# Linear attention block feeding a gated linear attention layer with expert routing

A Trainium2 kernel in raw Bass, and a series of changes to it. Each change is traced through the code, then its result is given.

Each engine runs its own instruction stream over two batches, and semaphores alone order the engines. In each batch a first phase walks 8 groups of 4 tiles of 128 rows to accumulate the attention context, and a second phase walks 32 tiles through `step`. A step works on the front of tile n and the back of tile n - 1, while `x1`, `xb`, `qb` and `ob` each have two slots chosen by the parity of the tile. Waits written with `cur(n)`, which is n + 2, and `prev(n)`, which is n + 1, belong to semaphores that start with one credit, while waits for a plain n + 1 count writes from zero. The SP queue loads `xb` and `qb` and stores most of the `ob` tiles, and the ACT queue stores the last two of each batch.

## The inputs

The reference program's inputs, by name, type and shape:

~~~text
L0_attn_x: float32 [2, 4096, 512]
L0_attn_w_qkv: float32 [1536, 512]
L0_attn_w_proj: float32 [512, 512]
L0_attn_b_proj: float32 [512]
L0_ffn_Wq: float32 [512, 512]
L0_ffn_Wk: float32 [512, 512]
L0_ffn_Wv: float32 [512, 512]
L0_ffn_Wqa: float32 [512, 64]
L0_ffn_Wqb: float32 [64, 512]
L0_ffn_Wka: float32 [512, 64]
L0_ffn_Wkb: float32 [64, 512]
L0_ffn_Wg1a: float32 [512, 16]
L0_ffn_Wg1b: float32 [16, 512]
L0_ffn_bg1: float32 [512]
L0_ffn_Wg2a: float32 [512, 16]
L0_ffn_Wg2b: float32 [16, 512]
L0_ffn_bg2: float32 [512]
L0_ffn_We: float32 [512, 4]
L0_ffn_Wga: float32 [512, 64]
L0_ffn_Wgb: float32 [64, 512]
L0_ffn_norm_w: float32 [64]
L0_ffn_Wo: float32 [512, 512]
~~~

## The kernel

This version passes the check below. Parts that the changes do not touch are left out, as marked.

~~~python
import concourse.bass as bass
from concourse import mybir
from contextlib import ExitStack
BATCH, SEQ, C = 2, 4096, 512
P = 128
KT = C // P
TILES = SEQ // P
GT = 4
GROUPS = TILES // GT
H1, D1 = 16, 32
H2, D2 = 8, 64
PAIRS = H2 // 2
NEXP = 4
REGION = 12804
PATHS = 1 + NEXP
LORA, GLR = 64, 16
ROW_G, ROW_ONE = LORA, LORA + 2 * GLR
HALF = P // 2
NORMALIZER = 16.0
EPS = 1e-5
EPS_Z = 1.1920928955078125e-07
W_SCALE = 64.0
LS_SCALE = 16.0
S_SCALE = 8.0
REGION2 = 13056
ACT_SET_LN_EXP = 6
CONSTS = {}
# ... lines 28 to 33 left out
N_CONSTS = _at
L_COLS = 2 * P + NEXP
def sandwich_kernel(nc, x_d, wqkv_d, wproj_d, bproj_d, wb_d, wl_d, ws_d, wo_d, nw_d, consts_d, out_d):
    f32, f16 = mybir.dt.float32, mybir.dt.float16
    ALU = mybir.AluOpType
    ACT = mybir.ActivationFunctionType
    X = mybir.AxisListType.X
    q_d = nc.dram_tensor("q_cols", [BATCH * TILES, P, KT * P], f32, kind="Internal").ap()
# ... lines 42 to 46 left out
    with ExitStack() as ctx:
        def sb(name, *shape, dt=f32):
            return ctx.enter_context(nc.sbuf_tensor(name, [P, *shape], dt))
# ... lines 50 to 60 left out
        def const(name):
            a, b = CONSTS[name]
            return cst[:, a:b]
# ... lines 64 to 67 left out
        CTXW = P + 1
# ... lines 69 to 73 left out
        def cut(*shape, own=0, dt=f32):
            n = 1
            for k in shape:
                n *= k
            words = n // 2 if dt == f16 else n
            a = (region, region2)[own][:, cursor[own]:cursor[own] + words]
            cursor[own] += words
            if dt == f16:
                a = a.bitcast(f16)
            if len(shape) == 1:
                return a
            names = "abcd"[:len(shape)]
            return a.rearrange(f"p ({' '.join(names)}) -> p {' '.join(names)}", **dict(zip(names, shape)))
        xn4 = cut(2, GT, C, dt=f16)
        xT4 = cut(2, 2, KT, GT * P, dt=f16)
        q4 = cut(GT, KT, P)
        kk, vv = cut(C), cut(KT, CTXW)
        xf4 = cut(GT, C)
        ctx_sum, ctx_blk = cut(KT, CTXW), cut(KT, P)
        assert cursor[0] <= REGION, cursor
        cursor[0] = GT * C
        w_in = cut(KT, 3 * C)
        cursor[0] = 0
        y, xn = cut(C), cut(2, C, dt=f16)
        xnf = y
        xnT, qz = cut(2, KT, P, dt=f16), cut(KT, P)
        logit_s, lowf = cut(4), cut(2, P)
        low = cut(4, P, dt=f16)
        gch = cut(3 * C)
        logsig = cut(3, C)
        ls16 = gch[:, 0:2 * C].bitcast(f16).rearrange("p (x a b) -> p x a b", x=2, a=2)
        v, vm = cut(C), cut(NEXP, C)
        ep1, em1, ep2, em2 = cut(C), cut(C), cut(C), cut(C)
        q1g, k1g, q2g, k2g = ep1, em1, ep2, em2
        kd = cut(C)
        q1T, k1T, q2T, k2T = cut(PAIRS, P), cut(PAIRS, P), cut(PAIRS, P), cut(PAIRS, P)
        assert cursor[0] <= REGION, cursor
        qm = cut(NEXP, PAIRS, P, own=1)
        am1, am2 = cut(2, PAIRS, P, own=1), cut(2, PAIRS, P, own=1)
        state = cut(PAIRS, PATHS, P, own=1)
        carry = cut(PAIRS, PATHS, D2, own=1)
        sil, x1 = cut(2, C, own=1), cut(2, C, own=1)
        loaded_at = cursor[1]
        xb, qb, ob = cut(2, C, own=1), cut(2, KT, P, own=1), cut(2, C, own=1)
        assert cursor[1] <= REGION2, cursor
        cursor[1] = loaded_at
# ... lines 120 to 145 left out
        psum = ctx.enter_context(nc.psum_tensor("psum", [P, 8, 512], f32))
# ... lines 147 to 149 left out
        def S(name):
            if name not in sems:
                sems[name] = ctx.enter_context(nc.semaphore(name))
            return sems[name]
        CREDITS = {
# ... lines 155 to 169 left out
        def cur(n):
            return n + 2
        def prev(n):
            return n + 1
        def loads(n, p):
            return (n - p) * 8 + 16
        def wait_alone(eng, sem, value):
            eng.wait_ge(sem, value)
            eng.nop(nofuse=True)
        def whole(ap):
            return ap.rearrange("p a b -> p (a b)")
        def batches(eng):
            return eng.Fori(0, BATCH)
        block = ctx.enter_context(nc.Block())
        @block.sync
        def _(sp):
            def load_group(g):
                sp.dma_start(x4, x_g[bass.ds(g, 1), :, :, :].rearrange("a p t c -> (a p) t c")).then_inc(S("x4_in"), 16)
            def store_q(g):
                wait_alone(sp, S("q_read"), g * KT + KT + 1)
                for t in range(GT):
                    sp.dma_start(q_g[bass.ds(g, 1), t, :, :].rearrange("a p c -> (a p) c"),
                                 q4[:, t, :, :].rearrange("p a b -> p (a b)")).then_inc(S("q4_out"), 16)
            def load(j, p):
                sp.dma_start(xb[:, p, :], x_p[bass.ds(j, 1), p, :, :].rearrange("a p c -> (a p) c")).then_inc(S(f"xb{p}_in"), 16)
                sp.dma_start(qb[:, p, :, :].rearrange("p a b -> p (a b)"),
                             q_p[bass.ds(j, 1), p, :, :].rearrange("a p c -> (a p) c")).then_inc(S(f"qb{p}_in"), 16)
            def store(j, p):
                wait_alone(sp, S("out_ok"), cur(j * 2 + p))
                sp.dma_start(out_p[bass.ds(j, 1), p, :, :].rearrange("a p c -> (a p) c"), ob[:, p, :]).then_inc(S(f"out{p}"), 16)
# ... lines 200 to 204 left out
            with batches(sp) as b:
                g0 = b * GROUPS
                wait_alone(sp, S("x1_ok"), b * TILES + 1)
                wait_alone(sp, S("qz_ok"), b * TILES + 1)
                load_group(g0)
                with sp.Fori(b * GROUPS, b * GROUPS + GROUPS - 1) as g:
# ... lines 211 to 219 left out
                with sp.Fori(b * (TILES // 2) + 1, b * (TILES // 2) + TILES // 2) as j:
                    for p in range(2):
                        wait_alone(sp, S("x1_ok"), j * 2 + p)
                        wait_alone(sp, S("qz_ok"), j * 2 + p)
                        load(j, p)
                        store(j - 1, p)
            for p in range(2):
                wait_alone(sp, S(f"out{p}"), BATCH * (TILES // 2 * 16) + 1)
        @block.tensor
        def _(pe):
# ... lines 230 to 233 left out
            def mm3(out, lhs, rhs, start, stop):
                mm(out, lhs(0), rhs(0), start=start, stop=False)
                mm(out, lhs(0), rhs(1), start=False, stop=False)
                return mm(out, lhs(1), rhs(0), start=False, stop=stop)
            def den(n, p, back=False):
                pe.wait_ge(S(f"qb{p}_in"), loads(n, p))
                if back:
# ... lines 241 to 245 left out
                last.then_inc(S("den_pe"), 1)
            def bc(n, ahead=True):
                pe.wait_ge(S("z_ok"), cur(n))
                if ahead:
# ... lines 250 to 253 left out
            def y_mm(n):
                pe.wait_ge(S("qz_ok"), cur(n))
                pe.wait_ge(S("e2_ok"), prev(n))
                for g in range(KT):
                    last = mm(bank[6], qz[:, g, :], mix[:, g, :], start=(g == 0), stop=(g == KT - 1))
                last.then_inc(S("y_pe"), 1)
            def xn_transpose(n):
                pe.wait_ge(S("xn_ok"), cur(n))
                for g in range(KT):
                    for part in range(2):
# ... lines 264 to 276 left out
            def label_bc(n):
                pe.wait_ge(S("labi_ok"), cur(n))
                pe.wait_ge(S("am2_ok"), prev(n))
                mm(bank[0][:, 0:P], ones, lab_i[:, :], start=True, stop=True).then_inc(S("rx_pe"), 1)
            def second(out, which, k):
                if which == 1:
                    return mm(out, low[:, 1, :], ws[:, 0, k, :], start=True, stop=True)
                h = slice(0, LORA) if which < 3 else slice(LORA, P)
                mm(out, low[:, which, :], ws[:, 0, k, :], start=True, stop=False)
                return mm(out, low[h, which, :], ws[h, 1, k, :], start=False, stop=True)
# ... lines 287 to 292 left out
            def wide(n, where, w0, done):
                for g in range(KT):
                    last = mm3(bank[where], lambda x: xnT[:, x, g, :], lambda x: wb[:, x, g, w0:w0 + C], g == 0, g == KT - 1)
                last.then_inc(S(done), 1)
            def project_v(n):
                pe.wait_ge(S("carry_ok"), prev(n))
                wide(n, 1, 2 * C, "v_pe")
            def project_q2(n):
                pe.wait_ge(S("mb_ok"), cur(n))
                second(bank[0], 2, 3).then_inc(S("q2_pe"), 1)
            def project_k(n):
                wide(n, 2, C, "k1_pe")
                pe.wait_ge(S("v_ok"), cur(n))
                second(bank[1], 3, 4).then_inc(S("k2_pe"), 1)
            def cumulate(n):
# ... lines 308 to 310 left out
                for gate, weights, done in ((0, centred16[:, :], "cum1_pe"), (1, same_d[:, :], "cum_pe")):
                    mm(bank[5 + gate], weights, ls16[:, 0, gate, :], start=True, stop=False)
                    mm(bank[5 + gate], weights, ls16[:, 1, gate, :], start=False, stop=True).then_inc(S(done), 1)
            def half_sums(n):
                pe.wait_ge(S("e1_ok"), cur(n))
# ... lines 316 to 370 left out
            def intra(n):
# ... lines 372 to 377 left out
                last.then_inc(S("o_pe"), 1)
            def og_transpose(n, ahead):
                pe.wait_ge(S("og_ok"), cur(n))
                if ahead:
# ... lines 382 to 387 left out
            def out_mm(n):
                pe.wait_ge(S("ogT_ok"), cur(n))
                for g in range(KT):
                    last = mm3(bank[4], lambda x: ogT[:, x, g, :], lambda x: wo[:, x, g, :], g == 0, g == KT - 1)
                last.then_inc(S("wo_pe"), 1)
            def step(n, p, front=True, back=True, ahead=True):
                m = n - 1
                if front:
                    y_mm(n)
                if back:
                    transposes(m, 0)
                    transposes(m, 1)
                    scores(m, front)
                    state_products(m)
                if front:
                    xn_transpose(n)
                if back:
                    inter(m, range(PAIRS // 2))
                if front:
                    low_rank(n)
                if back:
                    inter(m, range(PAIRS // 2, PAIRS))
                    intra(m)
                if front:
                    gates(n)
                    label_bc(n)
                    project_v(n)
                    project_q2(n)
                if ahead:
                    den(n + 1, 1 - p, back)
                if front:
                    project_k(n)
                    wide(n, 3, 0, "q1_pe")
                if back:
                    og_transpose(m, ahead)
                if front:
                    cumulate(n)
                if ahead:
                    bc(n + 1)
                if back:
                    out_mm(m)
                if front:
                    half_sums(n)
            with batches(pe) as b:
# ... lines 432 to 440 left out
                def context(g, t):
# ... lines 442 to 448 left out
                    last.then_inc(S("ctx_tile_pe"), 1)
                def group(g, p, ahead=True):
                    pe.wait_ge(S("xT4_full"), g * GT + GT + 1)
                    pe.wait_ge(S("q_read"), g * KT + 1)
# ... lines 453 to 486 left out
                for g in range(KT):
                    mm(bank[1 + g], ctx_sum[:, g, 0:P], wproj[:, g, :], start=True, stop=True).then_inc(S("mix_pe"), 1)
                pe.wait_ge(S("mix_ok"), b + 1)
                n0 = b * TILES
# ... lines 491 to 499 left out
        def _(act):
# ... lines 501 to 509 left out
            def rstd_of(n, k, done_stat, eps=zero_eps):
                act.wait_ge(S(done_stat), n + 1)
                ac(lnv[:, k, :], mv[:, k, 1:2], ACT.Ln, bias=eps[:, :]).then_inc(S(f"lnv{k}_ok"), 1)
                act.wait_ge(S(f"lnv{k}_ok"), n + 1)
                ac(rstd[:, k, :], lnv[:, k, :], ACT.Exp, scale=-0.5).then_inc(S(f"rstd{k}"), 1)
            def to_cols(n, dst, where, k, done):
                act.wait_ge(S("tr_pe"), n * 4 + 2 + k)
                ac(dst.rearrange("p a b -> p (a b)"), bank[where], ACT.Copy).then_inc(S(done), 1)
            def front_norm1(n):
                rstd_of(n, 0, "mv0_ok")
            def front_norm2(n):
                rstd_of(n, 1, "mv1_ok")
# ... lines 522 to 542 left out
            def front_sig(n):
                act.wait_ge(S("ls_ok"), cur(n))
                ac(ls16[:, 0].rearrange("p a b -> p (a b)"), logsig[:, 0:2, :].rearrange("p a b -> p (a b)"), ACT.Copy,
                   scale=LS_SCALE).then_inc(S("lsh_ok"), 1)
                ac(logsig[:, 2, :], logsig[:, 2, :], ACT.Exp).then_inc(S("sig_ok"), 1)
            def front_v(n):
                act.wait_ge(S("v_pe"), cur(n))
                act.wait_ge(S("vm_ok"), prev(n))
                ac(v, bank[1], ACT.Copy, scale=1.0 / W_SCALE).then_inc(S("v_ok"), 1)
            def front_ke(n):
                act.wait_ge(S("kd_ok"), cur(n))
                ac(kd, kd, ACT.Exp).then_inc(S("ke_ok"), 1)
            def front_exps(n):
                act.wait_ge(S("cum1_pe"), cur(n))
                act.wait_ge(S("tr_pe"), n * 4 + 1)
                act.wait_ge(S("u_pe"), prev(n))
                ac(ep1, bank[5], ACT.Exp, scale=1.0 / LS_SCALE)
                ac(em1, bank[5], ACT.Exp, scale=-1.0 / LS_SCALE).then_inc(S("e1_ok"), 1)
                act.wait_ge(S("cum_pe"), cur(n))
                ac(ep2, bank[6], ACT.Exp, scale=1.0 / LS_SCALE)
                ac(em2, bank[6], ACT.Exp, scale=-1.0 / LS_SCALE).then_inc(S("e2_ok"), 1)
            def front_exs(n, p):
                act.wait_ge(S("sum_pe"), cur(n))
                act.wait_ge(S("state_ok"), prev(n))
                ac(exs[:, p, :, :, :].rearrange("p a b c -> p (a b c)"), bank[5][:, 0:PAIRS * 10], ACT.Exp,
                   scale=1.0 / LS_SCALE).then_inc(S("exs_ok"), 1)
            def back_transposed(n):
                act.wait_ge(S("inter_pe"), prev(n))
                to_cols(n, q1T, 3, 0, "q1T_ok")
                act.wait_ge(S("a_pe"), n * 2 + 1)
                to_cols(n, k1T, 2, 1, "k1T_ok")
            def back_transposed2(n):
                act.wait_ge(S("qm_ok"), prev(n))
                to_cols(n, q2T, 0, 2, "q2T_ok")
                to_cols(n, k2T, 1, 3, "k2T_ok")
            def back_square(n):
                act.wait_ge(S("o_pe"), cur(n))
                act.wait_ge(S("og_ok"), prev(n))
                ac(osq[:, :], bank[4], ACT.Square).then_inc(S("osq_ok"), 1)
            def back_rms(n):
                act.wait_ge(S("oms_ok"), n + 2)
                ac(oln[:, :], oms[:, :], ACT.Ln, bias=zero_eps[:, :], scale=1.0 / D2).then_inc(S("oln_ok"), 1)
                act.wait_ge(S("oln_ok"), n + 1)
                ac(ors[:, :], oln[:, :], ACT.Exp, scale=-0.5).then_inc(S("ors_ok"), 1)
            def back_og(n):
                act.wait_ge(S("og_pe"), cur(n))
                act.wait_ge(S("wo_pe"), prev(n))
                ac(ogT[:, :, :, :].rearrange("p x a b -> p (x a b)"), bank16[4], ACT.Copy).then_inc(S("ogT_ok"), 1)
            def back_norm3(n):
                rstd_of(n, 2, "mv2_ok", eps_scaled)
            def step(n, p, front=True, back=True):
                m = n - 1
                if back:
                    back_transposed(m)
                    back_transposed2(m)
                if front:
                    front_norm1(n)
                    front_norm2(n)
                    front_low(n)
                if back:
                    back_square(m)
                if front:
                    front_gates(n, 0)
                if back:
                    back_rms(m)
                if front:
                    front_gates(n, 1)
                    front_v(n)
                    front_sig(n)
                if back:
                    back_og(m)
                if front:
                    front_exps(n)
                    front_ke(n)
                    front_exs(n, p)
                if back:
                    back_norm3(m)
            with batches(act) as b:
                def norm4(g):
                    act.wait_ge(S("mv1_all"), g + 1)
                    ac(lnv1[:, :, :], mv1[:, :, 1:2], ACT.Ln, bias=zero_eps[:, :]).then_inc(S("lnv_all"), 1)
                    act.wait_ge(S("lnv_all"), g + 1)
                    ac(rstd1[:, :, :], lnv1[:, :, :], ACT.Exp, scale=-0.5).then_inc(S("rstd1_all"), 1)
                def full4(g, p, t):
                    act.wait_ge(S("xT4_pe"), g * GT + t + 2)
                    ac(xT4[:, p, :, :, t * P:(t + 1) * P].rearrange("p x k c -> p (x k) c"),
                       bank16[t % 2].rearrange("p (k c) -> p k c", k=2 * KT), ACT.Copy).then_inc(S("xT4_full"), 1)
                def group(g, p, ahead=True):
                    act.wait_ge(S("q4_out"), g * (16 * GT) + 1)
                    for m in range(KT):
                        act.wait_ge(S("q_pe"), g * KT + m + 2)
                        ac(q4[:, :, m, :], bank[2 + m % 2].rearrange("p (t c) -> p t c", t=GT), ACT.Relu,
                           scale=1.0 / W_SCALE).then_inc(S("q_read"), 1)
                        if ahead and m == 0:
                            norm4(g + 1)
                    for t in range(GT):
                        act.wait_ge(S("kv_done"), 2 * (g * GT + t) + 2)
                        act.wait_ge(S("ctx_tile_pe"), g * GT + t + 1)
                        ac(kk, bank[4], ACT.Relu, scale=1.0 / W_SCALE).then_inc(S("kv0_full"), 1)
                        if ahead:
                            full4(g + 1, 1 - p, t)
                        act.wait_ge(S("kv_done"), 2 * (g * GT + t) + 3)
# ... lines 645 to 668 left out
                for p in range(2):
                    wait_alone(act, S("out_ok"), cur(n0 + TILES - 2 + p))
                    act.dma_start(out_p[bass.ds((b + 1) * (TILES // 2) - 1, 1), p, :, :].rearrange("a p c -> (a p) c"),
                                   ob[:, p, :]).then_inc(S(f"out{p}"), 16)
        @block.gpsimd
        def _(pool):
# ... lines 675 to 700 left out
            pool.wait_ge(S("late_taken"), 1)
            nc.gpsimd.tensor_tensor(whole(ws[:, 0, 0:2, :]), whole(ws[:, 0, 0:2, :]), gate_rows, ALU.add).then_inc(S("late_split"), 1)
            def back_qm(n):
                pool.wait_ge(S("q2T_ok"), cur(n))
# ... lines 705 to 710 left out
            def back_am(n):
                pool.wait_ge(S("am2_ok"), cur(n))
                pool.wait_ge(S("am1_ok"), cur(n))
                nc.gpsimd.tensor_tensor(am1[:, :, :, :], am1[:, :, :, :], am2[:, :, :, :], ALU.add).then_inc(S("am_ok"), 1)
            def front_vm(n):
                pool.wait_ge(S("v_ok"), cur(n))
# ... lines 717 to 721 left out
            def front_state(n):
# ... lines 723 to 726 left out
                for odd, done in ((0, "state_half"), (1, "state_ok")):
# ... lines 728 to 730 left out
                    nc.gpsimd.tensor_tensor(state[h, :, :, h], carry[h, :, :, :],
                                            decay[h, :, :].unsqueeze(3).to_broadcast([D2, PAIRS, PATHS, D2]),
                                            ALU.mult).then_inc(S(done), 1)
            def step(n, p, front=True, back=True):
                if back:
                    back_qm(n - 1)
                    back_am(n - 1)
                if front:
                    front_vm(n)
                    front_state(n)
            pool.wait_ge(S("late_split"), 1)
            with batches(pool) as b:
                wait_alone(pool, S("out_ok"), b * TILES + 1)
                pool.dma_start(wproj, wproj_d).then_inc(S("wproj_in"), 16)
                n0 = b * TILES
# ... lines 746 to 752 left out
        def _(dve):
# ... lines 754 to 759 left out
            ve.memset(exs[:, :, :, :, :], 1.0)
            ve.memset(mv[:, :, :], 1.0)
            dve.wait_ge(S("consts_in"), 16)
            ve.tensor_copy(ident16[:, :], ident)
            ve.tensor_copy(centred16[:, :], centred)
            ve.tensor_copy(halves16[:, :], halves)
            for k in range(KT):
                dve.wait_ge(S(f"wqkv{k}_in"), 16)
                dve.wait_ge(S("wqkv_high"), k + 1)
                last = ve.scalar_tensor_tensor(wqkv[:, 1, k, :], w_in[:, k, :], W_SCALE, wqkv[:, 0, k, :], ALU.mult, ALU.subtract)
            last.then_inc(S("setup"), 1)
            def flat(ap):
                return ap.rearrange("p a b -> p (a b)")
            def heads(ap):
                return ap.rearrange("p (h d) -> p h d", h=H2)
            def wide(ap, n):
                return ap.unsqueeze(2).to_broadcast([ap.shape[0], ap.shape[1], n])
            def stats(n, k, src):
                ve.bn_stats(st[:, k, :], src).then_inc(S(f"st{k}_ok"), 1)
                wait_alone(dve, S(f"st{k}_ok"), n + 1)
                ve.bn_aggr(mv[:, k, :], st[:, k, :]).then_inc(S(f"mv{k}_ok"), 1)
            def normed(n, k, dst, src, done, value):
                dve.wait_ge(S(f"rstd{k}"), n + 1)
                ve.tensor_scalar(dst, src, mv[:, k, 0:1], rstd[:, k, :], ALU.subtract, ALU.mult).then_inc(S(done), 1)
                dve.wait_ge(S(done), value)
            def split(n, dst, src, high, done):
                ve.tensor_copy(dst[:, 0], src).then_inc(S(high), 1)
                dve.wait_ge(S(high), n + 1)
                ve.tensor_tensor(dst[:, 1], src, dst[:, 0], ALU.subtract).then_inc(S(done), 1)
            def front_y(n):
                dve.wait_ge(S("y_pe"), cur(n))
                ve.tensor_tensor(y, bank[6], bproj[:, :], ALU.add).then_inc(S("y_ok"), 1)
            def front_y_stats(n):
                dve.wait_ge(S("y_ok"), cur(n))
                stats(n, 0, y)
            def front_residual(n, p):
                normed(n, 0, y, y, "yn_ok", n + 1)
                dve.wait_ge(S(f"xb{p}_in"), loads(n, p))
                ve.tensor_tensor(x1[:, p, :], xb[:, p, :], y, ALU.add).then_inc(S("x1_ok"), 1)
                dve.wait_ge(S("x1_ok"), cur(n))
                stats(n, 1, x1[:, p, :])
            def front_normed(n, p):
                dve.wait_ge(S("t_pe"), prev(n))
                normed(n, 1, xnf, x1[:, p, :], "xnf_ok", n + 1)
                split(n, xn, xnf, "xnh_ok", "xn_ok")
            def back_masks(n):
                dve.wait_ge(S("a_pe"), n * 2 + 2)
                dve.wait_ge(S("o_pe"), prev(n))
                for odd in range(2):
                    last = ve.tensor_tensor(am1[:, odd, :, :], bank[4 + odd].rearrange("p (a b) -> p a b", a=PAIRS),
                                            causal.unsqueeze(1).to_broadcast([P, PAIRS, P]), ALU.mult)
                last.then_inc(S("am1_ok"), 1)
            def back_masks2(n):
                dve.wait_ge(S("a_pe"), n * 2 + 3)
                dve.wait_ge(S("am_ok"), prev(n))
                for odd in range(2):
                    last = ve.tensor_tensor(am2[:, odd, :, :], bank[(6, 0)[odd]].rearrange("p (a b) -> p a b", a=PAIRS),
                                            same_c[:, :].unsqueeze(1).to_broadcast([P, PAIRS, P]), ALU.mult)
                last.then_inc(S("am2_ok"), 1)
            def back_carry(n):
                dve.wait_ge(S("u_pe"), cur(n))
                dve.wait_ge(S("state_ok"), cur(n))
                for odd in range(2):
                    h = slice(odd * D2, odd * D2 + D2)
                    ve.tensor_tensor(carry[h, :, 0, :], bank[1][h, :].rearrange("p (a b) -> p a b", a=PAIRS)[:, :, h],
                                     state[h, :, 0, h], ALU.add)
                    last = ve.tensor_tensor(carry[h, :, 1:PATHS, :], psum[h, 2:4, :].rearrange("p a (r e d) -> p (a r) e d", r=2, e=NEXP),
                                            state[h, :, 1:PATHS, h], ALU.add)
                last.then_inc(S("carry_ok"), 1)
            def front_low(n):
# ... lines 830 to 836 left out
                dve.wait_ge(S("lowh_ok"), n + 1)
                ve.tensor_tensor(low[g_low, 1, :], lowf[g, 0, :], low[g, 1, :], ALU.subtract)
                ve.tensor_tensor(low[down, 0:4:2, :], lowf[up, :, :], low[up, 0:4:2, :], ALU.subtract)
                ve.tensor_tensor(low[up, 3, :], lowf[down, 1, :], low[down, 3, :], ALU.subtract).then_inc(S("low_ok"), 1)
            def front_router(n):
                dve.wait_ge(S("low0_ok"), cur(n))
                ve.reduce_max(lmax[:, :], logit_s, X).then_inc(S("lmax_ok"), 1)
                dve.wait_ge(S("lmax_ok"), n + 1)
                ve.tensor_scalar(ldiff[:, :], logit_s, lmax[:, :], None, ALU.subtract).then_inc(S("ldiff_ok"), 1)
                dve.wait_ge(S("ldiff_ok"), n + 1)
                ve.scalar_tensor_tensor(lscore[:, :], ldiff[:, :], 0.0, score, ALU.is_equal, ALU.mult).then_inc(S("lscore_ok"), 1)
# ... lines 848 to 850 left out
                dve.wait_ge(S("rx_pe"), prev(n))
                ve.tensor_scalar(lab_i[:, :], ident, lab[:, :], None, ALU.mult).then_inc(S("labi_ok"), 1)
                dve.wait_ge(S("vm_ok"), prev(n))
                ve.tensor_scalar(m4[:, :], score, lab[:, :], None, ALU.is_equal).then_inc(S("m4_ok"), 1)
                dve.wait_ge(S("m4_ok"), n + 1)
                dve.wait_ge(S("sum_pe"), prev(n))
# ... lines 857 to 859 left out
                dve.wait_ge(S("rr_ok"), n + 1)
                ve.tensor_scalar(rq[:, :], rr[:, :], D2 ** -0.5, None, ALU.mult).then_inc(S("rq_ok"), 1)
            def front_masks(n):
                dve.wait_ge(S("rx_pe"), cur(n))
# ... lines 864 to 868 left out
                for e in range(NEXP):
                    last = ve.tensor_scalar(mb[:, e, :], row, float(NEXP - e), None, ALU.is_equal)
                last.then_inc(S("mb_ok"), 1)
            def front_logsig(n):
# ... lines 873 to 875 left out
                ve.scalar_tensor_tensor(flat(logsig), psum[:, 5:8, :].rearrange("p a b -> p (a b)"), 0.0, gch,
                                        ALU.min, ALU.subtract).then_inc(S("ls_ok"), 1)
            def front_sil(n, p):
                dve.wait_ge(S("sig_ok"), cur(n))
                ve.tensor_tensor(sil[:, p, :], bank[7], logsig[:, 2, :], ALU.mult).then_inc(S("sil_ok"), 1)
            def front_lslow(n):
                dve.wait_ge(S("lsh_ok"), n + 1)
                ve.scalar_tensor_tensor(flat(ls16[:, 1]), flat(logsig[:, 0:2, :]), LS_SCALE, flat(ls16[:, 0]),
                                        ALU.mult, ALU.subtract).then_inc(S("lsl_ok"), 1)
            def front_softmax(n):
                dve.wait_ge(S("k2_pe"), cur(n))
                ve.reduce_max(kmax[:, :], heads(bank[1]), X).then_inc(S("kmax_ok"), 1)
            def front_diff(n):
                dve.wait_ge(S("kmax_ok"), n + 1)
                dve.wait_ge(S("kr_ok"), prev(n))
                dve.wait_ge(S("k2g_ok"), prev(n))
                ve.tensor_tensor(heads(kd), heads(bank[1]), wide(kmax[:, :], D2), ALU.subtract).then_inc(S("kd_ok"), 1)
            def front_softmax2(n):
                dve.wait_ge(S("ke_ok"), cur(n))
                ve.reduce_sum(ksum[:, :], heads(kd), X).then_inc(S("ksum_ok"), 1)
                dve.wait_ge(S("ksum_ok"), n + 1)
                ve.reciprocal(krec[:, :], ksum[:, :]).then_inc(S("krec_ok"), 1)
                dve.wait_ge(S("krec_ok"), n + 1)
                ve.tensor_scalar(kfac[:, :], krec[:, :], rr[:, :], None, ALU.mult).then_inc(S("kfac_ok"), 1)
                dve.wait_ge(S("kfac_ok"), n + 1)
                ve.tensor_tensor(heads(kd), heads(kd), wide(kfac[:, :], D2), ALU.mult).then_inc(S("kr_ok"), 1)
            def front_gated_1(n):
                dve.wait_ge(S("e1_ok"), cur(n))
                dve.wait_ge(S("q1_pe"), cur(n))
                ve.scalar_tensor_tensor(q1g, bank[3], D2 ** -0.5 / W_SCALE, ep1, ALU.mult, ALU.mult).then_inc(S("q1g_ok"), 1)
                ve.scalar_tensor_tensor(k1g, bank[2], 1.0 / W_SCALE, em1, ALU.mult, ALU.mult).then_inc(S("k1g_ok"), 1)
            def front_gated_q2(n):
                dve.wait_ge(S("e2_ok"), cur(n))
                dve.wait_ge(S("rq_ok"), n + 1)
                ve.scalar_tensor_tensor(q2g, bank[0], rq[:, :], ep2, ALU.mult, ALU.mult).then_inc(S("q2g_ok"), 1)
            def front_gated_k(n):
                dve.wait_ge(S("kr_ok"), cur(n))
                ve.tensor_tensor(k2g, kd, em2, ALU.mult).then_inc(S("k2g_ok"), 1)
            def front_decay(n, p):
                dve.wait_ge(S("exs_ok"), cur(n))
                dve.wait_ge(S("state_ok"), prev(n))
                ve.tensor_tensor(decay[:, :, :], exs[:, 1 - p, :, :, 1], exs[:, p, :, :, 0], ALU.mult).then_inc(S("decay_ok"), 1)
            def ahead_z(n):
                dve.wait_ge(S("den_pe"), cur(n))
                dve.wait_ge(S("bc_pe"), prev(n))
                ve.tensor_scalar(z[0:H1, :], bank[4][0:H1, 0:P], EPS_Z, None, ALU.add).then_inc(S("zd_ok"), 1)
                dve.wait_ge(S("zd_ok"), n + 1)
                ve.reciprocal(z[0:H1, :], z[0:H1, :]).then_inc(S("z_ok"), 1)
            def ahead_qz(n, p):
                dve.wait_ge(S("bc_pe"), cur(n))
                dve.wait_ge(S("y_pe"), prev(n))
                ve.tensor_tensor(flat(qz), bank[7], flat(qb[:, p, :, :]), ALU.mult).then_inc(S("qz_ok"), 1)
            def back_norm(n):
                dve.wait_ge(S("osq_ok"), cur(n))
                ve.reduce_sum(oms[:, :], heads(osq[:, :]), X).then_inc(S("oms_ok"), 1)
            def back_normed(n, p):
                dve.wait_ge(S("ors_ok"), n + 1)
                ve.tensor_tensor(heads(og[:, :]), heads(bank[4]), wide(ors[:, :], D2), ALU.mult).then_inc(S("on_ok"), 1)
            def back_gated(n, p):
                dve.wait_ge(S("on_ok"), cur(n))
                ve.tensor_tensor(og[:, :], og[:, :], sil[:, p, :], ALU.mult).then_inc(S("ogf_ok"), 1)
            def back_split(n):
                dve.wait_ge(S("ogf_ok"), n + 1)
                dve.wait_ge(S("og_pe"), prev(n))
                split(n, og16[:, :, :], og[:, :], "ogh_ok", "og_ok")
            def back_stats(n):
                dve.wait_ge(S("wo_pe"), cur(n))
                stats(n, 2, bank[4])
            def back_out(n, p):
                dve.wait_ge(S(f"out{p}"), (n - p) * 8 + 1)
                normed(n, 2, ob[:, p, :], bank[4], "obn_ok", n + 2)
            def back_residual(n, p):
                ve.tensor_tensor(ob[:, p, :], ob[:, p, :], x1[:, p, :], ALU.add).then_inc(S("out_ok"), 1)
            def step(n, p, front=True, back=True, ahead=True, late=True):
                m, mp = n - 1, 1 - p
                if front:
                    front_y(n)
                    front_y_stats(n)
                if late:
                    back_residual(n - 2, p)
                if front:
                    front_residual(n, p)
                if back:
                    back_masks(m)
                if front:
                    front_normed(n, p)
                if back:
                    back_masks2(m)
                    back_carry(m)
                if front:
                    front_low(n)
                    front_router(n)
                if back:
                    back_norm(m)
                if front:
                    front_masks(n)
                if back:
                    back_normed(m, mp)
                    back_gated(m, mp)
                    back_split(m)
                if front:
                    front_logsig(n)
                if ahead:
                    ahead_z(n + 1)
                if front:
                    front_lslow(n)
                    front_softmax(n)
                    front_sil(n, p)
                    front_diff(n)
                    front_gated_1(n)
                if ahead:
                    ahead_qz(n + 1, mp)
                if front:
                    front_gated_q2(n)
                if back:
                    back_stats(m)
                if front:
                    front_softmax2(n)
                    front_gated_k(n)
                    front_decay(n, p)
                if back:
                    back_out(m, mp)
            with batches(dve) as b:
                dve.wait_ge(S("out_ok"), b * TILES + 1)
                ve.memset(vv[:, :, P:CTXW], 1.0)
                ve.memset(ctx_sum[:, :, :], 0.0).then_inc(S("ctx_zero"), 1)
                dve.wait_ge(S("ctx_zero"), b + 1)
                def norm4(g):
                    dve.wait_ge(S("x4_in"), g * 16 + 16)
                    for t in range(GT):
                        last = ve.bn_stats(st1[:, t, :], x4[:, t, :])
                    last.then_inc(S("st1_all"), 1)
                    wait_alone(dve, S("st1_all"), g + 1)
                    for t in range(GT):
                        last = ve.bn_aggr(mv1[:, t, :], st1[:, t, :])
                    last.then_inc(S("mv1_all"), 1)
                    dve.wait_ge(S("rstd1_all"), g + 1)
                    for t in range(GT):
                        last = ve.tensor_scalar(xf4[:, t, :], x4[:, t, :], mv1[:, t, 0:1], rstd1[:, t, :], ALU.subtract, ALU.mult)
                    last.then_inc(S("xf4_ok"), 1)
                    dve.wait_ge(S("xf4_ok"), cur(g))
                    dve.wait_ge(S("xT4_pe"), g * GT + 1)
                    ve.tensor_copy(flat(xn4[:, 0]), flat(xf4)).then_inc(S("xh4_ok"), 1)
                    dve.wait_ge(S("xh4_ok"), g + 1)
                    ve.tensor_tensor(flat(xn4[:, 1]), flat(xf4), flat(xn4[:, 0]), ALU.subtract).then_inc(S("xn4_ok"), 1)
                def add_context(g):
                    dve.wait_ge(S("ctx_tile_pe"), g * GT + GT + 1)
                    for k in range(2):
                        last = ve.tensor_tensor(ctx_sum[:, 2 * k:2 * k + 2, :],
                                                bank[6 + k][:, 0:2 * CTXW].rearrange("p (a b) -> p a b", a=2),
                                                ctx_sum[:, 2 * k:2 * k + 2, :], ALU.add)
                    last.then_inc(S("ctx_ok"), 1)
                g0 = b * GROUPS
                norm4(g0)
                with dve.Fori(b * GROUPS, b * GROUPS + GROUPS - 1) as g:
                    norm4(g + 1)
                    add_context(g)
                    dve.wait_ge(S("ctx_ok"), cur(g))
                add_context(g0 + GROUPS - 1)
                dve.wait_ge(S("ctx_ok"), cur(g0 + GROUPS - 1))
                ve.tensor_tensor(kden[:, :, :], sel_den, ctx_sum[:, :, P:CTXW].to_broadcast([P, KT, P]), ALU.mult)
                ve.tensor_tensor(ctx_blk[:, :, :], ctx_sum[:, :, 0:P], blocks.unsqueeze(1).to_broadcast([P, KT, P]), ALU.mult)\
                    .then_inc(S("ctx_blk_ok"), 1)
                dve.wait_ge(S("late_split"), 1)
                ve.memset(state, 0.0)
                ve.memset(carry, 0.0).then_inc(S("carry_zero"), 1)
                dve.wait_ge(S("carry_zero"), b + 1)
                dve.wait_ge(S("ctxT_ok"), b + 1)
                n0 = b * TILES
                ahead_z(n0)
                ahead_qz(n0, 0)
                step(n0, 0, back=False, late=False)
                step(n0 + 1, 1, late=False)
                with dve.Fori(b * TILES + 2, b * TILES + TILES - 2, 2) as n:
                    step(n, 0)
                    step(n + 1, 1)
                step(n0 + TILES - 2, 0)
                step(n0 + TILES - 1, 1, ahead=False)
                step(n0 + TILES, 0, front=False, ahead=False)
                back_residual(n0 + TILES - 1, 1)
def layouts(i):
    import numpy as np
    def tiles(w):
        return np.ascontiguousarray(w.reshape(w.shape[0] // P, P, w.shape[1]).transpose(1, 0, 2))
    a = {k: np.asarray(v) for k, v in i.items()}
    low = np.zeros((C, L_COLS), np.float32)
    low[:, 0:LORA] = a["L0_ffn_Wga"]
    low[:, ROW_G:ROW_G + GLR] = a["L0_ffn_Wg1a"]
    low[:, ROW_G + GLR:ROW_ONE] = a["L0_ffn_Wg2a"]
    low[:, P:P + LORA] = a["L0_ffn_Wqa"]
    low[:, P + LORA:2 * P] = a["L0_ffn_Wka"]
    low[:, 2 * P:] = a["L0_ffn_We"]
    second = np.zeros((P, 5, C), np.float32)
    for gate, (w, bias) in enumerate((("L0_ffn_Wg1b", "L0_ffn_bg1"), ("L0_ffn_Wg2b", "L0_ffn_bg2"))):
        for rows in range(0, ROW_ONE, 2 * GLR):
            second[rows + gate * GLR:rows + gate * GLR + GLR, gate] = a[w]
        second[ROW_ONE:ROW_ONE + 2, gate] = a[bias]
    for k, w in ((2, "L0_ffn_Wgb"), (3, "L0_ffn_Wqb"), (4, "L0_ffn_Wkb")):
        second[0:LORA, k] = second[LORA:, k] = a[w]
    cst = np.zeros((P, N_CONSTS), np.float32)
    s, t = np.arange(P)[:, None], np.arange(P)[None, :]
    def put(name, value):
        lo, hi = CONSTS[name]
        cst[:value.shape[0], lo:hi] = value
    put("ident", np.eye(P))
    put("causal", t >= s)
    put("centred", (1.0 * (t >= s) - 1.0 * (s < HALF)) / NORMALIZER)
    put("halves", np.concatenate([s < HALF, s >= HALF], 1) / NORMALIZER)
    put("blocks", s // D1 == t // D1)
    head = np.arange(KT)[:, None] * (P // D1) + np.arange(P)[None, :] // D1
    sel = np.arange(P)[:, None, None] == head[None]
    put("sel_bc", sel.reshape(P, KT * P))
    put("sel_den", sel.transpose(2, 1, 0).reshape(P, KT * P))
    put("score", np.broadcast_to(np.arange(NEXP, 0, -1)[None], (P, NEXP)))
    put("one_rows", (s >= ROW_ONE) / S_SCALE)
    takes_low = ((s >= 2 * GLR) & (s < 4 * GLR)) | (s == ROW_ONE + 1)
    put("take_low", takes_low)
    put("take_high", ~takes_low)
    put("ones", np.ones((P, P)))
    return {
        "x": np.ascontiguousarray(a["L0_attn_x"].reshape(BATCH * SEQ, C)),
        "wqkv": tiles(a["L0_attn_w_qkv"].T),
        "wproj": tiles(a["L0_attn_w_proj"].T),
        "bproj": np.ascontiguousarray(np.broadcast_to(a["L0_attn_b_proj"][None], (P, C))),
        "wb": tiles(np.concatenate([a["L0_ffn_Wq"], a["L0_ffn_Wk"], a["L0_ffn_Wv"]], 1)),
        "wl": tiles(low),
        "ws": second,
        "wo": tiles(a["L0_ffn_Wo"]),
        "nw": np.ascontiguousarray(np.tile(a["L0_ffn_norm_w"], 2)[:, None]),
        "consts": cst,
    }
def kernel(**inputs):
# ... lines 1108 to 1112 left out
    args = [nc.dram_tensor(f"{n}_in", a.shape, mybir.dt.from_np(a.dtype), kind="ExternalInput").ap() for n, a in arrays.items()]
    out = nc.dram_tensor("out_rows", (BATCH * SEQ, C), mybir.dt.float32, kind="ExternalOutput").ap()
# ... lines 1115 to 1118 left out
~~~

## The check

Each version is built for the chip and then run in the instruction-level simulator with its race detector on. The run must end, and the outputs must be finite and agree with the reference within bounds. A version can fail by a data race (a PSUM bank conflict among them), a semaphore race, a deadlock, NaN or inf, wrong values, a read of memory that it has not written, or a refusal by the build. The simulator fills memory that was never written with NaN and refuses most reads of bytes that still belong to an earlier tile.

## Change 1, to the kernel above

~~~diff
--- before.py
+++ after.py
@@ -95,7 +95,7 @@
         w_in = cut(KT, 3 * C)
         cursor[0] = 0
         y, xn = cut(C), cut(2, C, dt=f16)
-        xnf = y
+        xc = y
         xnT, qz = cut(2, KT, P, dt=f16), cut(KT, P)
         logit_s, lowf = cut(4), cut(2, P)
         low = cut(4, P, dt=f16)
@@ -612,8 +612,8 @@
                 if back:
                     back_og(m)
                 if front:
+                    front_ke(n)
                     front_exps(n)
-                    front_ke(n)
                     front_exs(n, p)
                 if back:
                     back_norm3(m)
@@ -792,16 +792,24 @@
             def front_y_stats(n):
                 dve.wait_ge(S("y_ok"), cur(n))
                 stats(n, 0, y)
+                dve.wait_ge(S("mv0_ok"), n + 1)
+                ve.tensor_scalar(y, y, mv[:, 0, 0:1], None, ALU.subtract).then_inc(S("yc_ok"), 1)
             def front_residual(n, p):
-                normed(n, 0, y, y, "yn_ok", n + 1)
+                dve.wait_ge(S("yc_ok"), n + 1)
+                dve.wait_ge(S("rstd0"), n + 1)
                 dve.wait_ge(S(f"xb{p}_in"), loads(n, p))
-                ve.tensor_tensor(x1[:, p, :], xb[:, p, :], y, ALU.add).then_inc(S("x1_ok"), 1)
+                ve.scalar_tensor_tensor(x1[:, p, :], y, rstd[:, 0, :], xb[:, p, :], ALU.mult, ALU.add).then_inc(S("x1_ok"), 1)
                 dve.wait_ge(S("x1_ok"), cur(n))
                 stats(n, 1, x1[:, p, :])
-            def front_normed(n, p):
+                dve.wait_ge(S("mv1_ok"), n + 1)
+                ve.tensor_scalar(xc, x1[:, p, :], mv[:, 1, 0:1], None, ALU.subtract).then_inc(S("xc_ok"), 1)
+            def front_normed(n):
+                dve.wait_ge(S("xc_ok"), n + 1)
+                dve.wait_ge(S("rstd1"), n + 1)
                 dve.wait_ge(S("t_pe"), prev(n))
-                normed(n, 1, xnf, x1[:, p, :], "xnf_ok", n + 1)
-                split(n, xn, xnf, "xnh_ok", "xn_ok")
+                ve.tensor_scalar(xn[:, 0], xc, rstd[:, 1, :], None, ALU.mult).then_inc(S("xnh_ok"), 1)
+                dve.wait_ge(S("xnh_ok"), n + 1)
+                ve.scalar_tensor_tensor(xn[:, 1], xc, rstd[:, 1, :], xn[:, 0], ALU.mult, ALU.subtract).then_inc(S("xn_ok"), 1)
             def back_masks(n):
                 dve.wait_ge(S("a_pe"), n * 2 + 2)
                 dve.wait_ge(S("o_pe"), prev(n))
@@ -897,6 +905,7 @@
                 ve.reciprocal(krec[:, :], ksum[:, :]).then_inc(S("krec_ok"), 1)
                 dve.wait_ge(S("krec_ok"), n + 1)
                 ve.tensor_scalar(kfac[:, :], krec[:, :], rr[:, :], None, ALU.mult).then_inc(S("kfac_ok"), 1)
+            def front_scaled(n):
                 dve.wait_ge(S("kfac_ok"), n + 1)
                 ve.tensor_tensor(heads(kd), heads(kd), wide(kfac[:, :], D2), ALU.mult).then_inc(S("kr_ok"), 1)
             def front_gated_1(n):
@@ -944,22 +953,17 @@
             def back_out(n, p):
                 dve.wait_ge(S(f"out{p}"), (n - p) * 8 + 1)
                 normed(n, 2, ob[:, p, :], bank[4], "obn_ok", n + 2)
-            def back_residual(n, p):
                 ve.tensor_tensor(ob[:, p, :], ob[:, p, :], x1[:, p, :], ALU.add).then_inc(S("out_ok"), 1)
-            def step(n, p, front=True, back=True, ahead=True, late=True):
+            def step(n, p, front=True, back=True, ahead=True):
                 m, mp = n - 1, 1 - p
                 if front:
                     front_y(n)
                     front_y_stats(n)
-                if late:
-                    back_residual(n - 2, p)
                 if front:
                     front_residual(n, p)
+                    front_normed(n)
                 if back:
                     back_masks(m)
-                if front:
-                    front_normed(n, p)
-                if back:
                     back_masks2(m)
                     back_carry(m)
                 if front:
@@ -982,6 +986,7 @@
                     front_softmax(n)
                     front_sil(n, p)
                     front_diff(n)
+                    front_softmax2(n)
                     front_gated_1(n)
                 if ahead:
                     ahead_qz(n + 1, mp)
@@ -990,9 +995,9 @@
                 if back:
                     back_stats(m)
                 if front:
-                    front_softmax2(n)
+                    front_decay(n, p)
+                    front_scaled(n)
                     front_gated_k(n)
-                    front_decay(n, p)
                 if back:
                     back_out(m, mp)
             with batches(dve) as b:
@@ -1044,15 +1049,12 @@
                 n0 = b * TILES
                 ahead_z(n0)
                 ahead_qz(n0, 0)
-                step(n0, 0, back=False, late=False)
-                step(n0 + 1, 1, late=False)
-                with dve.Fori(b * TILES + 2, b * TILES + TILES - 2, 2) as n:
-                    step(n, 0)
-                    step(n + 1, 1)
-                step(n0 + TILES - 2, 0)
+                step(n0, 0, back=False)
+                with dve.Fori(b * TILES + 1, b * TILES + TILES - 1, 2) as n:
+                    step(n, 1)
+                    step(n + 1, 0)
                 step(n0 + TILES - 1, 1, ahead=False)
                 step(n0 + TILES, 0, front=False, ahead=False)
-                back_residual(n0 + TILES - 1, 1)
 def layouts(i):
     import numpy as np
     def tiles(w):
~~~

The change replaces the `normed` calls for `y` and `x1` with separate centring and scaling, splits `front_scaled` from `front_softmax2`, folds `back_residual` into `back_out`, and reorders several steps including `front_ke`. Two things are to be checked: whether `kd_ok` can be reached without anything that `front_exps` signals, and whether `x1[:, p, :]` still holds its tile when `back_out` adds it to `ob`.

`front_ke(n)` waits for `kd_ok` at `cur(n)`, and `front_diff(n)` adds one count per tile. `front_diff` waits for `kmax_ok`, raised by `front_softmax` earlier in the same step, and for `kr_ok` and `k2g_ok` at `prev(n)`, which are counts of the previous tile. The Vector engine's waits on `e1_ok` and `e2_ok` stand in `front_gated_1` and `front_gated_q2`, after `front_diff`; on TensorE `project_k(n)` precedes `half_sums(n)`, and `y_mm(n)` waits for `e2_ok` at `prev(n)`, a count of the previous tile. So `kd_ok` needs no signal of `front_exps(n)`. `front_softmax2(n)` then receives `ke_ok` and raises `kfac_ok` to n + 1 once, which is the count `front_scaled(n)` awaits.

Tile m writes its slot of `x1` in step m, and the next write to that slot belongs to tile m + 2. `back_out(m, mp)` ends step m + 1 with `mp = 1 - p`, the slot of m, and its add follows the wait on `obn_ok` inside `normed`. The steps are 0, 1 to 30 in the loop, 31, and 32 without a front, so each of the 32 tiles is added from an intact slot and raises `out_ok` once. The new `xc` lies on the bytes of `y`, but its write follows the wait on `x1_ok` at `cur(n)`, so the instruction that reads `y` has finished.

Verdict: it passes the check.

Result: the version passed the check.

## Change 2, on top of change 1

~~~diff
--- before.py
+++ after.py
@@ -953,8 +953,9 @@
             def back_out(n, p):
                 dve.wait_ge(S(f"out{p}"), (n - p) * 8 + 1)
                 normed(n, 2, ob[:, p, :], bank[4], "obn_ok", n + 2)
+            def back_residual(n, p):
                 ve.tensor_tensor(ob[:, p, :], ob[:, p, :], x1[:, p, :], ALU.add).then_inc(S("out_ok"), 1)
-            def step(n, p, front=True, back=True, ahead=True):
+            def step(n, p, front=True, back=True, ahead=True, late=True):
                 m, mp = n - 1, 1 - p
                 if front:
                     front_y(n)
~~~

The change moves the addition of `x1` into `ob`, with its `out_ok` increment, from `back_out` into a function `back_residual`, and gives the Vector engine's `step` a parameter `late`. Two things are to be checked: whether `ob` includes `x1` before it is stored, and whether `out_ok` rises once per tile for every wait on it.

In the version it starts from, `back_out` is the caller of the add, and `step` contains no call to `back_residual`. The diff puts the add and its `.then_inc(S("out_ok"), 1)` into that function, adds no call, and never reads `late`. So `ob` keeps only what `normed` wrote and never receives `x1`. Storing it would give wrong values, but the store waits for `out_ok` first.

`dve.wait_ge(S("out_ok"), b * TILES + 1)` asks for 1 before the first tile, so one credit is there at the start, and nothing raises it now. In SP's pass j = 1, `load(1, 0)` is followed by `store(0, 0)`, which waits for `cur(0)`, which is 2. SP stops there, so `load(1, 1)` is never issued.

TensorE's `den(3, 1)` waits for `qb1_in` at `loads(3, 1)`, which is 32, and slot 1 has had one load, 16. `den_pe` thus stays at 1 + 3 = 4, and the Vector engine's `ahead_z(3)` in step 2 waits for `cur(3)`, which is 5. The remaining engines run out of signals behind these: a deadlock.

Verdict: it deadlocks.

Result: the version deadlocked.

~~~text
DeadlockException: Deadlock detected!
simulate(): machine quiescent with 5 timeline(s) still parked — deadlock:
  The program has branches, so an instruction said to be still to come may never run.
  Core 0: SP is stuck at I-206 (EventSemaphore, just before kernel.py:199): out_ok (Sem151) is 1 and must be >= 2. Everything found on this core that adds to it has run; DVE I-3333 (EventSemaphore, just before kernel.py:757) is the last in program order.
  Core 0: DVE is stuck at I-3871 (EventSemaphore, just before kernel.py:930): den_pe (Sem174) is 4 and must be >= 5. PE I-1271 (Matmult, kernel.py:245) adds 1 on each pass of its loop, and PE is stuck in that loop at I-1855; 3 more instructions would add to it.
[cut]
~~~

## Change 3, on top of change 1

~~~diff
--- before.py
+++ after.py
@@ -995,9 +995,9 @@
                 if back:
                     back_stats(m)
                 if front:
+                    front_softmax2(n)
+                    front_gated_k(n)
                     front_decay(n, p)
-                    front_scaled(n)
-                    front_gated_k(n)
                 if back:
                     back_out(m, mp)
             with batches(dve) as b:
~~~

The change replaces the `front_scaled` call after `back_stats` with a call to `front_softmax2`, and places `front_decay` after `front_gated_k`. Two things are to be checked: whether `ksum_ok`, `krec_ok` and `kfac_ok` counts of `n + 1` still identify the write each wait is meant to cover, and whether `kr_ok` reaches `cur(n)` before `front_gated_k` must proceed.

In the version it starts from, `step` already calls `front_softmax2(n)` between `front_diff` and `front_gated_1`. With this call the function runs twice per step. For n = 0 the first pass raises `ksum_ok`, `krec_ok` and `kfac_ok` to 1. The second pass issues `ve.reduce_sum(ksum[:, :], heads(kd), X)`, and then `dve.wait_ge(S("ksum_ok"), n + 1)` asks for 1, which the first pass supplied. `ve.reciprocal(krec[:, :], ksum[:, :])` therefore reads `ksum` with no wait that covers the second sum. The latest of the engine's own results that any wait covers is the first pass's reciprocal, through `krec_ok`; the wait on `rq_ok` in `front_gated_q2` covers an older one. This read is a data race.

Both sums read the same `kd`, so on a chip this race alone would leave the numbers unchanged; the check objects to the missing order.

At the second place `front_scaled` is no longer called, and it holds the increment of `kr_ok`. `front_gated_k(0)` would wait for 2 with the count at 1 and would hang on a chip too. The reciprocal precedes it in the queue, so the race is met first.

Verdict: it fails with a data race.

Result: the version failed with a data race.

~~~text
RaceCondition: Single-core race (core 0)
READ(ksum) without proper synchronization with prior op WRITE(ksum) which is DVE instruction #195, but this READ is only synchronized with DVE instructions through #189.
Prior Instruction I-3594 : DVE TensorReduce wait:S[ke_ok]>=R[DVE_tmp_3478] out=[dt.float32@ksum_set:[[8, 128], [1, 8]]] in=[dt.float32@region_set+10244:[[12804, 128], [64, 8], [1, 64]]] op=AluOpType.add axis=AxisListType.X  update:S[ksum_ok]++1
Current Instruction I-3596 : DVE Reciprocal wait:S[ksum_ok]>=R[DVE_tmp_3364] out=[dt.float32@krec_set:[[8, 128], [1, 8]]] in=[dt.float32@ksum_set:[[8, 128], [1, 8]]]  update:S[krec_ok]++1
~~~
